# A change to a kernel

A Trainium2 kernel in Tile for eight cores. Each change is traced through the code before it is run; then its result is given, and at the end why.

## The inputs

From the reference program:

~~~python
kernel_name = 'mk_macaron_d1_jaxref_r4_f91575'
~~~

The reference program's inputs, by name, type and shape, before any split over the cores:

~~~text
L0_attn_x: bfloat16 [8, 1024, 256]
L0_attn_W_kv: bfloat16 [256, 64]
L0_attn_g_kv: bfloat16 [64]
L0_attn_W_kdec: bfloat16 [64, 256]
L0_attn_W_vdec: bfloat16 [64, 256]
L0_attn_W_q: bfloat16 [256, 128]
L0_attn_W_qdec: bfloat16 [128, 256]
L0_attn_W_krope: bfloat16 [256, 512]
L0_attn_W_qrope: bfloat16 [128, 512]
L0_attn_W_o: bfloat16 [256, 256]
L0_ffn_W: bfloat16 [256, 256]
L0_ffn_b: bfloat16 [256]
L0_ffn_R: bfloat16 [8, 256]
L0_ffn_A: bfloat16 [8, 16, 256]
L0_ffn_B: bfloat16 [8, 256, 16]
~~~

## The kernel

This version passes the check below.

~~~python
import ml_dtypes
import numpy as np
import concourse.bass as bass
from concourse import mybir
ACT = mybir.ActivationFunctionType
ALU = mybir.AluOpType
AX = mybir.AxisListType
F32 = mybir.dt.float32
BF = mybir.dt.bfloat16
T = 1024
D = 256
NH = 16
NT = 8
QB = 256
NB = 4
E = 8
SCALE = 1.0 / float(np.sqrt(48.0))
REC_LO = 2.0 ** -60
REC_HI = 2.0 ** 60
GROUPS = [list(range(8))]
def input_shard_spec():
    return {"L0_attn_x": (("core_a", "core_b", "hbm"), None, None)}
def _table():
    inv = 1.0 / 10000.0 ** (np.arange(0, 32, 2, dtype=np.float32) / 32)
    fr = np.outer(np.arange(T, dtype=np.float32), inv)
    tab = np.concatenate([np.cos(fr), np.cos(fr), -np.sin(fr), np.sin(fr)], -1)
    return np.ascontiguousarray(
        tab.reshape(NT, 128, 64).transpose(1, 0, 2).reshape(128, NT * 64)
    ).astype(ml_dtypes.bfloat16)
def kernel(tc, ins, outs):
    nc = tc.nc
    V, S, G, SP = nc.vector, nc.scalar, nc.gpsimd, nc.sync
    class Glued:
        prev = None
        def _issue(self, fn, *args, **kw):
            if self.prev is None:
                mm = fn(*args, **kw)
            else:
                with tc.high_priority(offset=2000):
                    mm = fn(*args, **kw)
                tc.add_manual_dep(
                    mm.ins, self.prev.ins.name,
                    mybir.DependencyInfo(
                        mybir.DependencyClass.NoSync, mybir.DependencyReason.SCHED_ONLY
                    ),
                    reason="one step's matmuls stay together",
                )
            self.prev = mm
            return mm
        def matmul(self, *args, **kw):
            return self._issue(nc.tensor.matmul, *args, **kw)
        def transpose(self, *args, **kw):
            return self._issue(nc.tensor.transpose, *args, **kw)
    PE = Glued()
    out = outs[0]
    x = ins["L0_attn_x"]
    g = {k.replace("L0_attn_", "").replace("L0_ffn_", "f"): v for k, v in ins.items()}
    S.preload_act_table_set("natural_log_exp_and_others")
    tab_d = nc.inline_tensor(_table(), name="rope_tab")
    tb_d = nc.inline_tensor(
        np.tile(-4e-6 * np.arange(8, dtype=np.float32), (128, 1)), name="tb_tab"
    )
    from contextlib import ExitStack, nullcontext
    with ExitStack() as es:
        cpool = es.enter_context(tc.sbuf_pool(name="const", bufs=1))
        wpool = es.enter_context(tc.sbuf_pool(name="work", bufs=3))
        ppool = es.enter_context(tc.sbuf_pool(name="probs", bufs=10))
        ps_s = es.enter_context(tc.psum_pool(name="ps_s", bufs=2))
        ps_a = es.enter_context(tc.psum_pool(name="ps_a", bufs=1))
        ps_m = [es.enter_context(tc.psum_pool(name=f"ps_m{i}", bufs=1)) for i in range(3)]
        def ct(shape, dt, name):
            return cpool.tile(shape, dt, name=name)
        def wt(shape, dt, name):
            return wpool.tile(shape, dt, name=name, tag=name)
        held = {}
        spare = [0, 1, 2]
        def mbank(dt):
            i = spare.pop(0)
            t_ = ps_m[i].tile(
                [128, 512 if dt == F32 else 1024], dt, name=f"m{i}", tag=f"m{i}"
            )
            held[id(t_)] = (t_, i)
            return t_
        def sbank(dt):
            t_ = mbank(dt)
            free(t_, False)
            return t_
        ident = ct([128, 128], BF, "ident")
        G.memset(ident[:], 1.0)
        G.affine_select(
            ident[:], ident[:], pattern=[[1, 128]], compare_op=ALU.is_equal,
            fill=0.0, base=0, channel_multiplier=-1,
        )
        x_sb = ct([128, NT, D], BF, "x_sb")
        def load_x(b, eng):
            eng.dma_start(
                out=x_sb[:, 2 * b : 2 * b + 2, :],
                in_=x[0, b * QB : (b + 1) * QB, :].rearrange("(t p) d -> p t d", p=128),
            )
        load_x(0, SP)
        w_ld = ct([128, 2, 256], BF, "w_ld")
        SP.dma_start(out=w_ld[:], in_=g["fW"].rearrange("(c p) d -> p c d", p=128))
        a_ld = ct([128, 256], BF, "a_ld")
        SP.dma_start(out=a_ld[:], in_=g["fA"].rearrange("e r d -> (e r) d"))
        r_ld = ct([8, 256], BF, "r_ld")
        SP.dma_start(out=r_ld[:], in_=g["fR"][:, :])
        load_x(1, SP)
        tb = ct([128, 8], F32, "tb")
        G.dma_start(out=tb[:], in_=tb_d[:])
        b_ld = ct([128, 2, E, 16], BF, "b_ld")
        for c in range(2):
            S.dma_start(
                out=b_ld[:, c, :, :],
                in_=g["fB"][:, c * 128 : (c + 1) * 128, :].rearrange("e p r -> p e r"),
            )
        bias_row = ct([128, 512], BF, "bias_row")
        V.memset(bias_row[:], 0.0)
        SP.dma_start(out=bias_row[0:1, 0:256], in_=g["fb"].rearrange("(o d) -> o d", o=1))
        SP.dma_start(out=bias_row[0:1, 256:512], in_=g["fb"].rearrange("(o d) -> o d", o=1))
        wq = ct([128, 2, 128], BF, "wq")
        SP.dma_start(out=wq[:], in_=g["W_q"].rearrange("(c p) d -> p c d", p=128))
        wkv = ct([128, 2, 64], BF, "wkv")
        SP.dma_start(out=wkv[:], in_=g["W_kv"].rearrange("(c p) d -> p c d", p=128))
        gkv = ct([64, 1], BF, "gkv")
        G.dma_start(out=gkv[:], in_=g["g_kv"].rearrange("(p o) -> p o", o=1))
        wkd_l = ct([64, 512], BF, "wkd_l")
        G.dma_start(out=wkd_l[:, 0:256], in_=g["W_kdec"][:, :])
        G.dma_start(out=wkd_l[:, 256:512], in_=g["W_vdec"][:, :])
        wkr = ct([128, 2, 512], BF, "wkr")
        SP.dma_start(out=wkr[:], in_=g["W_krope"].rearrange("(c p) d -> p c d", p=128))
        tab = ct([128, NT, 64], BF, "tab")
        SP.dma_start(out=tab[:].rearrange("p t d -> p (t d)"), in_=tab_d[:])
        wqr = ct([128, 512], BF, "wqr")
        G.dma_start(out=wqr[:], in_=g["W_qrope"][:, :])
        wqd = ct([128, 256], BF, "wqd")
        G.dma_start(out=wqd[:], in_=g["W_qdec"][:, :])
        load_x(2, SP)
        load_x(3, SP)
        wo = ct([128, 2, 256], BF, "wo")
        SP.dma_start(out=wo[:], in_=g["W_o"].rearrange("(c p) o -> p c o", p=128))
        ones_row = ct([128, 128], BF, "ones_row")
        V.memset(ones_row[:], 0.0)
        V.memset(ones_row[0:1, :], 0.5)
        eps5 = ct([128, 1], F32, "eps5")
        V.memset(eps5[:], 1e-5)
        eps6 = ct([128, 1], F32, "eps6")
        V.memset(eps6[:], 1e-6)
        x1 = ct([128, NT, D], BF, "x1")
        qP = ct([128, 8, T], BF, "qP")
        kP = ct([128, 8, T], BF, "kP")
        gkvf = ct([64, 1], F32, "gkvf")
        G.tensor_copy(gkvf[:], gkv[:])
        vaug = ct([128, NT, NH, 32], BF, "vaug")
        G.memset(vaug[:, :, :, 16:32], 1.0)
        tms = {}
        for nm in "kq":
            for par in range(2):
                t_ = ct([128, 16, 64], BF, f"tm{nm}{par}")
                G.memset(t_[:, :, 48:64], 0.0)
                tms[nm, par] = t_
        kvs = []
        for par in range(2):
            t_ = ct([128, 2, 128], BF, f"kvn{par}")
            G.memset(t_[:, :, 64:128], 0.0)
            kvs.append(t_)
        kvT = ct([128, T], BF, "kvT")
        qcT = ct([128, T], BF, "qcT")
        recs = ct([128, NB, 4, 2, 4], F32, "recs")
        bad_in = ct([128, 8, 8], BF, "bad_in")
        bad_i = ct([1, 1], mybir.dt.int32, "bad_i")
        ones_c = ct([128, 1], BF, "ones_c")
        V.memset(ones_c[:], 1.0)
        banks = [3]
        def need(n=1):
            while banks[0] < n:
                yield 0.1
            banks[0] -= n
        def free(t_, counted=True):
            spare.append(held.pop(id(t_))[1])
            if counted:
                banks[0] += 1
        class Misc:
            pass
        Misc.need, Misc.free, Misc.bank = need, free, mbank
        class Idle:
            @staticmethod
            def need():
                return iter(())
            @staticmethod
            def free(t_):
                pass
            @staticmethod
            def bank(dt):
                t_ = ps_s.tile([128, 2, 512], F32, name="s", tag="s")
                return t_[:, 0, :] if dt == F32 else t_[:, 0, :].bitcast(BF)
        wcat = ct([128, 2, 392], BF, "wcat")
        bT = ct([128, 256], BF, "bT")
        wkd = ct([128, 512], BF, "wkd")
        V.memset(wkd[64:128, :], 0.0)
        def prep_w():
            pts = []
            yield from need(2)
            for c in range(2):
                pt = mbank(BF)
                pts.append(pt)
                for oc in range(2):
                    PE.transpose(
                        pt[:, oc * 128 : oc * 128 + 128],
                        w_ld[:, oc, c * 128 : c * 128 + 128],
                        ident[:],
                    )
                PE.transpose(pt[:, 256:384], a_ld[:, c * 128 : c * 128 + 128], ident[:])
                PE.transpose(
                    pt[:, 384:392], r_ld[:, c * 128 : c * 128 + 128], ident[0:8, 0:8]
                )
            yield 0.6
            for c in range(2):
                S.copy(wcat[:, c, 256:392], pts[c][:, 256:392])
            for c in range(2):
                S.mul(wcat[:, c, 0:256], pts[c][:, 0:256], 0.5)
                free(pts[c])
            yield 0.1
        def prep_b():
            yield from need()
            pt = mbank(BF)
            for oc in range(2):
                PE.transpose(
                    pt[:, oc * 128 : oc * 128 + 128],
                    b_ld[:, oc, :, :].rearrange("p e r -> p (e r)"),
                    ident[:],
                )
            yield 0.5
            S.mul(bT[:], pt[:, 0:256], 0.5)
            free(pt)
            yield 0.1
        def prep_kd():
            G.tensor_scalar_mul(wkd[0:64, :], wkd_l[:], gkvf[:])
            yield 0.1
        def _ix(b, t):
            if isinstance(t, slice):
                return slice(2 * b + t.start, 2 * b + t.stop)
            return 2 * b + t
        def layernorm(xin, res, nt=2, mem=Misc):
            mv = wt([128, nt, 2], F32, f"mv{nt}")
            sts = [wt([128, 6], F32, f"st{t}") for t in range(nt)]
            for t in range(nt):
                V.bn_stats(sts[t][:], xin(t))
            for t in range(nt):
                V.bn_aggr(mv[:, t, :], sts[t][:])
            yield 1.0
            rs = wt([128, nt], F32, f"rs{nt}")
            S.activation(rs[:], mv[:, :, 1], ACT.Ln, bias=eps5[:])
            S.activation(rs[:], rs[:], ACT.Exp, scale=-0.5)
            yield 0.6
            xn = wt([128, nt, D], BF, f"xn{nt}")
            for t in range(nt):
                V.tensor_scalar(
                    xn[:, t, :], xin(t), mv[:, t, 0:1], rs[:, t : t + 1],
                    op0=ALU.subtract, op1=ALU.mult,
                )
            yield 0.6
            yield from mem.need()
            pt = mem.bank(BF)
            ptv = pt[:, 0 : 256 * nt].rearrange("p (t c k) -> p t c k", t=nt, c=2)
            for t in range(nt):
                for c in range(2):
                    PE.transpose(
                        ptv[:, t, c, :], xn[:, t, c * 128 : c * 128 + 128], ident[:]
                    )
            yield 0.6
            xt = wt([128, nt, 2, 128], BF, f"xt{nt}")
            V.tensor_copy(xt[:], ptv)
            mem.free(pt)
            res.append(xt)
            yield 0.45
        def ffn(xin, dst, nt=2, mem=Misc):
            res = []
            yield from layernorm(xin, res, nt, mem)
            xt = res[0]
            yield from mem.need()
            pa = mem.bank(F32)
            hl = pa[:, 0 : 136 * nt].rearrange("p (t c) -> p t c", t=nt)
            pgt = pa[:, 272 : 272 + 64 * nt].bitcast(BF).rearrange("p (t k) -> p t k", t=nt)
            for t in range(nt):
                for c in range(2):
                    PE.matmul(
                        hl[:, t, :], xt[:, t, c, :], wcat[:, c, 256:392],
                        start=(c == 0), stop=(c == 1),
                    )
            yield 0.6
            lg = wt([128, nt, E], F32, f"lg{nt}")
            m8 = wt([128, nt, E], F32, f"m8{nt}")
            V.tensor_tensor(
                lg[:], hl[:, :, 128:136], tb[:].unsqueeze(1).to_broadcast([128, nt, E]),
                op=ALU.add,
            )
            yield 0.2
            for t in range(nt):
                V.max(m8[:, t, :], lg[:, t, :])
            yield 0.25
            d = wt([128, nt, E], F32, f"d{nt}")
            V.tensor_tensor(
                d[:], lg[:], m8[:, :, 0:1].to_broadcast([128, nt, E]), op=ALU.subtract
            )
            yield 0.25
            e = wt([128, nt, E], F32, f"e{nt}")
            em = wt([128, nt, E], F32, f"em{nt}")
            ss = wt([128, nt], F32, f"ss{nt}")
            s2 = wt([128, nt], F32, f"s2{nt}")
            for t in range(nt):
                S.activation(e[:, t, :], d[:, t, :], ACT.Exp, accum_out=ss[:, t : t + 1])
            yield 0.35
            for t in range(nt):
                V.scalar_tensor_tensor(
                    em[:, t, :], lg[:, t, :], m8[:, t, 1:2], e[:, t, :],
                    op0=ALU.is_ge, op1=ALU.mult, accum_out=s2[:, t : t + 1],
                )
            yield 0.2
            V.scalar_tensor_tensor(s2[:], ss[:], 1e-6, s2[:], op0=ALU.mult, op1=ALU.add)
            yield 0.2
            r = wt([128, nt], F32, f"r{nt}")
            V.reciprocal(r[:], s2[:])
            yield 0.2
            gh = wt([128, nt, 128], BF, f"gh{nt}")
            for t in range(nt):
                V.scalar_tensor_tensor(
                    gh[:, t, :].rearrange("p (e r) -> p e r", e=E),
                    hl[:, t, 0:128].rearrange("p (e r) -> p e r", e=E),
                    r[:, t : t + 1],
                    em[:, t, :].unsqueeze(2).to_broadcast([128, E, 16]),
                    op0=ALU.mult, op1=ALU.mult,
                )
            yield from mem.need()
            py = mem.bank(F32)
            PE.matmul(
                py[:, 0 : 256 * nt], ones_row[:], bias_row[:, 0 : 256 * nt],
                start=True, stop=False,
            )
            for t in range(nt):
                for c in range(2):
                    PE.matmul(
                        py[:, t * 256 : t * 256 + 256], xt[:, t, c, :], wcat[:, c, 0:256],
                        start=False, stop=False,
                    )
            yield 0.5
            for t in range(nt):
                PE.transpose(pgt[:, t, :], gh[:, t, :], ident[:])
            yield 0.45
            ghT = wt([128, nt, 128], BF, f"ghT{nt}")
            V.tensor_copy(ghT[:], pgt)
            mem.free(pa)
            yield 0.35
            for t in range(nt):
                PE.matmul(
                    py[:, t * 256 : t * 256 + 256], ghT[:, t, :], bT[:],
                    start=False, stop=(t == nt - 1),
                )
            yield 0.6
            V.tensor_tensor(
                dst, xin(slice(0, nt)),
                py[:, 0 : 256 * nt].rearrange("p (t d) -> p t d", t=nt), op=ALU.add
            )
            mem.free(py)
            yield 0.8
        def rope(b, t, nm, xt):
            early = b < 2
            tt = 2 * b + t
            ts = slice(tt * 128, tt * 128 + 128)
            dstP = kP if nm == "k" else qP
            cosb = tab[:, tt, 0:32].unsqueeze(1).to_broadcast([128, 16, 32])
            sinb = (
                tab[:, tt, 32:64]
                .rearrange("p (s d) -> p s d", s=2)
                .unsqueeze(1)
                .to_broadcast([128, 16, 2, 16])
            )
            cp = S.copy if early else V.tensor_copy
            tm = tms[nm, tt % 2]
            yield from need()
            raw = mbank(F32)
            if nm == "k":
                for c in range(2):
                    PE.matmul(
                        raw[:], xt[:, t, c, :], wkr[:, c, :],
                        start=(c == 0), stop=(c == 1),
                    )
            else:
                PE.matmul(raw[:], qcT[:, ts], wqr[:], start=True, stop=True)
            yield 0.6
            m1 = wt([128, 512], BF, "m1")
            m2 = wt([128, 512], BF, "m2")
            if early:
                rw = wt([128, 512], BF, "rw")
                S.copy(rw[:], raw[:])
                free(raw)
                yield 0.65
            else:
                rw = raw
            V.tensor_tensor(
                m1[:].rearrange("p (h d) -> p h d", d=32),
                rw[:].rearrange("p (h d) -> p h d", d=32),
                cosb, op=ALU.mult,
            )
            V.tensor_tensor(
                m2[:].rearrange("p (h s d) -> p h s d", s=2, d=16),
                rw[:].rearrange("p (h s d) -> p h s d", s=2, d=16)[:, :, ::-1, :],
                sinb, op=ALU.mult,
            )
            if not early:
                free(raw)
            yield from need()
            pc = mbank(F32)
            if nm == "k":
                PE.matmul(pc[:], kvT[:, ts], wkd[:], start=True, stop=True)
            else:
                PE.matmul(pc[:, 0:256], qcT[:, ts], wqd[:], start=True, stop=True)
            yield 1.3
            (V if early else G).tensor_tensor(
                tm[:, :, 0:32],
                m1[:].rearrange("p (h d) -> p h d", d=32),
                m2[:].rearrange("p (h d) -> p h d", d=32),
                op=ALU.add,
            )
            cp(tm[:, :, 32:48], pc[:, 0:256].rearrange("p (h d) -> p h d", d=16))
            if nm == "k":
                cp(
                    vaug[:, tt, :, 0:16],
                    pc[:, 256:512].rearrange("p (h d) -> p h d", d=16),
                )
            free(pc)
            yield (0.6 if early else 1.3)
            yield from need()
            pt = mbank(BF)
            ptv = pt[:].rearrange("p (x k) -> p x k", x=8)
            for p in range(8):
                PE.transpose(
                    ptv[:, p, :],
                    tm[:, 2 * p : 2 * p + 2, :].rearrange("p a e -> p (a e)"),
                    ident[:],
                )
            yield 0.9
            (S.copy if early and nm == "k" else V.tensor_copy)(dstP[:, :, ts], ptv)
            free(pt)
            yield 0.8
        def proj(b):
            early = b < 2
            gapr = 1.3 if early else 2.0
            t0 = b * QB
            tok = slice(t0, t0 + QB)
            res = []
            yield from layernorm(lambda t: x1[:, _ix(b, t), :], res)
            xt = res[0]
            xtv = xt[:].rearrange("p t c k -> p c t k")
            yield from need()
            pq = mbank(F32)
            pk = pq[:, 256:384].rearrange("p (t k) -> p t k", t=2)
            pkt = pq[:, 384:512].bitcast(BF).rearrange("p (t k) -> p t k", t=2)
            for t in range(2):
                for c in range(2):
                    PE.matmul(
                        pk[:, t, :], xt[:, t, c, :], wkv[:, c, :],
                        start=(c == 0), stop=(c == 1),
                    )
            for c in range(2):
                PE.matmul(
                    pq[:, 0:256].rearrange("p (t k) -> p t k", t=2), wq[:, c, :], xtv[:, c],
                    start=(c == 0), stop=(c == 1),
                )
            yield 0.9
            kmv = wt([128, 2, 2], F32, "kmv")
            sts = [wt([128, 6], F32, f"kst{t}") for t in range(2)]
            (S.copy if early else V.tensor_copy)(qcT[:, tok], pq[:, 0:256])
            for t in range(2):
                V.bn_stats(sts[t][:], pk[:, t, :])
            for t in range(2):
                V.bn_aggr(kmv[:, t, :], sts[t][:])
            for i, (nm, t) in enumerate(
                (("q", 0), ("k", 0), ("q", 1), ("k", 1)) if b == NB - 1
                else (("q", 0), ("q", 1), ("k", 0), ("k", 1))
            ):
                spawn(f"r{nm}{b}{t}", rope(b, t, nm, xt), 0.6 + gapr * i)
            yield 0.6
            ms = wt([128, 2], F32, "ms")
            V.tensor_tensor(ms[:], kmv[:, :, 0], kmv[:, :, 0], op=ALU.mult)
            yield 0.2
            V.tensor_tensor(ms[:], ms[:], kmv[:, :, 1], op=ALU.add)
            yield 0.2
            S.activation(ms[:], ms[:], ACT.Ln, bias=eps6[:])
            S.activation(ms[:], ms[:], ACT.Exp, scale=-0.5)
            yield 0.6
            kvn = kvs[b % 2]
            for t in range(2):
                V.tensor_scalar_mul(kvn[:, t, 0:64], pk[:, t, :], ms[:, t : t + 1])
            yield 0.5
            for t in range(2):
                PE.transpose(pkt[:, t, :], kvn[:, t, :], ident[:])
            yield 0.45
            V.tensor_copy(kvT[:, tok], pkt.rearrange("p t k -> p (t k)"))
            free(pq)
            yield 0.3
        LAG = 3
        def attention(b, res):
            att = wt([128, 2, NH, 16], BF, "att")
            res.append(att)
            pend = []
            def av(grp, kb, q0, prv, acc, last):
                for j in range(4):
                    PE.matmul(
                        acc[32 * j : 32 * j + 32, q0:QB],
                        vaug[:, kb, 4 * grp + j, :],
                        prv[:, j % 2, j // 2, :],
                        start=(kb == 0),
                        stop=last,
                        tile_position=(0, 32 * j),
                    )
                if last:
                    spawn(f"nrm{b}{grp}", normalise(grp, acc), 0.35)
            def normalise(grp, acc):
                numb = wt([128, QB], BF, "numb")
                V.tensor_copy(numb[:], acc[:, 0:QB])
                yield 0.5
                pt = acc[:, 256:384].bitcast(BF)
                ptv = pt[:, 0:256].rearrange("p (t j e) -> p t j e", t=2, j=4)
                for t in range(2):
                    PE.transpose(
                        pt[:, t * 128 : t * 128 + 128],
                        numb[:, t * 128 : t * 128 + 128], ident[:],
                    )
                yield 0.4
                rec = recs[:, b, grp]
                V.reciprocal(rec, ptv[:, :, :, 16])
                yield 0.25
                V.tensor_tensor(
                    att[:, :, 4 * grp : 4 * grp + 4, :], ptv[:, :, :, 0:16],
                    rec.unsqueeze(3).to_broadcast([128, 2, 4, 16]), op=ALU.mult,
                )
                yield 0.3
            for grp in range(4):
                acc = ps_a.tile([128, 512], F32, name="acc", tag="acc")
                for kb in range(2 * b + 2):
                    q0 = 128 if kb == 2 * b + 1 else 0
                    w = QB - q0
                    sc = ps_s.tile([128, 2, 512], F32, name="s", tag="s")
                    pr = ppool.tile([128, 2, 512], BF, name="pr", tag="pr")
                    scv = sc[:, :, 0 : 2 * w].rearrange("p a (m q) -> p a m q", m=2)
                    prv = pr[:, :, 0 : 2 * w].rearrange("p a (m q) -> p a m q", m=2)
                    for m in range(2):
                        p = 2 * grp + m
                        for a in range(2):
                            PE.matmul(
                                scv[:, a, m, :],
                                kP[64 * a : 64 * a + 64, p, kb * 128 : kb * 128 + 128],
                                qP[64 * a : 64 * a + 64, p, b * QB + q0 : (b + 1) * QB],
                                start=True, stop=True,
                            )
                    S.activation(prv, scv, ACT.Exp, scale=SCALE)
                    if kb >= 2 * b:
                        mv = prv[:, :, :, 0:128]
                        G.affine_select(
                            mv, mv, pattern=[[0, 2], [0, 2], [1, 128]],
                            compare_op=ALU.is_ge, fill=0.0, base=0,
                            channel_multiplier=-1,
                        )
                    pend.append((grp, kb, q0, prv, acc, kb == 2 * b + 1))
                    PE.prev = None
                    if len(pend) > LAG:
                        av(*pend.pop(0))
                    yield 0.93 if q0 == 0 else 0.5
            while pend:
                av(*pend.pop(0))
                yield 0.35
        def tail_attention(t, res):
            b = NB - 1
            att = ct([128, 1, NH, 16], BF, f"att_t{t}")
            res.append(att)
            pend = []
            nk = 2 * b + t + 1
            qs = slice(b * QB + t * 128, b * QB + t * 128 + 128)
            def av(grp, kbs, prv, acc, first, last):
                for i, kb in enumerate(kbs):
                    for j in range(4):
                        PE.matmul(
                            acc[32 * j : 32 * j + 32, 0:128],
                            vaug[:, kb, 4 * grp + j, :],
                            prv[:, j % 2, j // 2, i, :],
                            start=(first and i == 0),
                            stop=(last and i == len(kbs) - 1),
                            tile_position=(0, 32 * j),
                        )
                if last:
                    spawn(f"nrm{b}{t}{grp}", normalise(grp, acc), 0.3)
            def normalise(grp, acc):
                numb = wt([128, 128], BF, "numb1")
                V.tensor_copy(numb[:], acc[:, 0:128])
                yield 0.4
                pt = acc[:, 256:320].bitcast(BF)
                ptv = pt[:, 0:128].rearrange("p (j e) -> p j e", j=4)
                PE.transpose(pt[:, 0:128], numb[:], ident[:])
                yield 0.4
                rec = recs[:, b, grp, t]
                V.reciprocal(rec, ptv[:, :, 16])
                yield 0.2
                V.tensor_tensor(
                    att[:, 0, 4 * grp : 4 * grp + 4, :], ptv[:, :, 0:16],
                    rec.unsqueeze(2).to_broadcast([128, 4, 16]), op=ALU.mult,
                )
                yield 0.25
            for grp in range(4):
                acc = ps_a.tile([128, 512], F32, name="acc", tag="acc")
                k0s = list(range(0, nk, 2))
                if grp > 0 or t == 1:
                    k0s = k0s[-1:] + k0s[:-1]
                for k0 in k0s:
                    kbs = list(range(k0, min(k0 + 2, nk)))
                    n = len(kbs)
                    sc = ps_s.tile([128, 2, 512], F32, name="s", tag="s")
                    pr = ppool.tile([128, 2, 512], BF, name="pr", tag="pr")
                    scv = sc[:, :, 0 : 256 * n].rearrange("p a (m i q) -> p a m i q", m=2, i=n)
                    prv = pr[:, :, 0 : 256 * n].rearrange("p a (m i q) -> p a m i q", m=2, i=n)
                    with tc.high_priority(offset=60):
                        for m in range(2):
                            p = 2 * grp + m
                            for i, kb in enumerate(kbs):
                                for a in range(2):
                                    PE.matmul(
                                        scv[:, a, m, i, :],
                                        kP[64 * a : 64 * a + 64, p, kb * 128 : kb * 128 + 128],
                                        qP[64 * a : 64 * a + 64, p, qs],
                                        start=True, stop=True,
                                    )
                        S.activation(
                            pr[:, :, 0 : 256 * n], sc[:, :, 0 : 256 * n], ACT.Exp, scale=SCALE
                        )
                    if kbs[-1] == nk - 1:
                        mv = prv[:, :, :, n - 1, :]
                        G.affine_select(
                            mv, mv, pattern=[[0, 2], [0, 2], [1, 128]],
                            compare_op=ALU.is_ge, fill=0.0, base=0,
                            channel_multiplier=-1,
                        )
                    pend.append((grp, kbs, prv, acc, k0 == k0s[0], k0 == k0s[-1]))
                    PE.prev = None
                    if len(pend) > LAG:
                        av(*pend.pop(0))
                    yield 0.93 if n == 2 else 0.5
            while pend:
                av(*pend.pop(0))
                yield 0.35
        parts = [(0, 2), (2, 2), (4, 2), (6, 1), (7, 1)]
        stages = [
            ct([128, 8, nt, D], BF, f"stage{t0}") for t0, nt in parts
        ]
        safe = [
            nc.dram_tensor(f"safe_stage{b}", [8, 128, 2, D], BF)[:].rearrange("r p t d -> p r t d")
            for b in range(NB)
        ]
        NS = len(parts) + 1
        cc = es.enter_context(
            tc.collective(
                replica_groups=GROUPS,
                shared_outs=[s[:] for s in stages] + safe + [bad_in[:]],
                sems=NS + NB + 1,
            )
        )
        def guard():
            okl = wt([128, NB * 32], F32, "okl")
            okr = wt([128, NB * 32], F32, "okr")
            rf = recs[:].rearrange("p b g t j -> p (b g t j)")
            G.tensor_scalar(okl[:], rf, REC_LO, None, op0=ALU.is_ge)
            G.tensor_scalar(okr[:], rf, REC_HI, None, op0=ALU.is_le)
            G.tensor_tensor(okr[:], okl[:], okr[:], op=ALU.mult)
            yield 1.0
            okm = wt([128, 1], F32, "okm")
            V.tensor_reduce(okm[:], okr[:], op=ALU.min, axis=AX.X)
            bad = wt([128, 8], BF, "bad")
            V.tensor_scalar(
                bad[:], okm[:].to_broadcast([128, 8]), 0.5, None, op0=ALU.is_lt
            )
            yield 0.5
            inc = cc.remote_dma_broadcast_einops(
                bad_in[:], bad[:], remote_sem=cc.sems[NS + NB], repeat="R p f -> S p R f"
            )
            cc.wait_inc(cc.sems[NS + NB], inc, acquire=[bad_in[:]])
            yield 3.0
            bm = wt([128, 1], F32, "bm")
            V.tensor_reduce(
                bm[:], bad_in[:].rearrange("p r f -> p (r f)"), op=ALU.max, axis=AX.X
            )
            bmb = wt([128, 1], BF, "bmb")
            V.tensor_copy(bmb[:], bm[:])
            yield 0.3
            yield from need()
            pb_ = mbank(F32)
            PE.matmul(pb_[0:1, 0:1], bmb[:], ones_c[:], start=True, stop=True)
            yield 0.4
            V.tensor_scalar_min(bad_i[:], pb_[0:1, 0:1], 1.0)
            free(pb_)
            yield 0.2
        def safe_attention(b):
            att = wt([128, 2, NH, 16], BF, "att")
            PE.prev = None
            for t in range(2):
                tt = 2 * b + t
                w = tt * 128 + 128
                for h in range(NH):
                    p, r0 = h // 2, 64 * (h % 2)
                    sc = ps_s.tile([128, 2, 512], F32, name="s", tag="s")
                    scf = sc[:].rearrange("p a c -> p (a c)")
                    for c0 in range(0, w, 512):
                        c1 = min(c0 + 512, w)
                        PE.matmul(
                            scf[:, c0:c1],
                            qP[r0 : r0 + 64, p, tt * 128 : tt * 128 + 128],
                            kP[r0 : r0 + 64, p, c0:c1],
                            start=True, stop=True,
                        )
                    ss = fpool.tile([128, T], F32, name="ss_f", tag="ss_f")
                    V.tensor_copy(ss[:, 0:w], scf[:, 0:w])
                    G.affine_select(
                        ss[:, w - 128 : w], ss[:, w - 128 : w], pattern=[[-1, 128]],
                        compare_op=ALU.is_ge, fill=-3e38, base=0, channel_multiplier=1,
                    )
                    mx = fpool.tile([128, 1], F32, name="mx_f", tag="mx_f")
                    V.tensor_reduce(mx[:], ss[:, 0:w], op=ALU.max, axis=AX.X)
                    V.tensor_scalar(
                        ss[:, 0:w], ss[:, 0:w], mx[:], None, op0=ALU.subtract
                    )
                    pq_ = fpool.tile([128, T], BF, name="pq_f", tag="pq_f")
                    S.activation(pq_[:, 0:w], ss[:, 0:w], ACT.Exp, scale=SCALE)
                    pt = sbank(BF)
                    for kb in range(tt + 1):
                        PE.transpose(
                            pt[:, kb * 128 : kb * 128 + 128],
                            pq_[:, kb * 128 : kb * 128 + 128], ident[:],
                        )
                    pT = fpool.tile([128, T], BF, name="pT_f", tag="pT_f")
                    V.tensor_copy(pT[:, 0:w], pt[:, 0:w])
                    pa_ = sbank(F32)
                    for kb in range(tt + 1):
                        PE.matmul(
                            pa_[:, 0:32], pT[:, kb * 128 : kb * 128 + 128],
                            vaug[:, kb, h, :], start=(kb == 0), stop=(kb == tt),
                        )
                    rc = fpool.tile([128, 1], F32, name="rc_f", tag="rc_f")
                    V.reciprocal(rc[:], pa_[:, 16:17])
                    V.tensor_scalar_mul(att[:, t, h, :], pa_[:, 0:16], rc[:])
            return att
        def send(t0, nt, ob, stage, sem, rows=slice(0, 128)):
            if sem < NS:
                dst, pat = stage[rows], "R p t d -> S p R t d"
            else:
                dst, pat = stage.rearrange("p r t d -> r p t d"), "R p t d -> S R p t d"
            inc = cc.remote_dma_broadcast_einops(
                dst, ob[rows], remote_sem=cc.sems[sem], repeat=pat
            )
            cc.wait_inc(cc.sems[sem], inc, acquire=[stage[rows]])
            for t in range(nt):
                SP.dma_start(
                    out=out[
                        :, (t0 + t) * 128 + rows.start : (t0 + t) * 128 + rows.stop, :
                    ].rearrange("r p d -> p r d"),
                    in_=stage[rows, :, t, :],
                )
        def post(t0, nt, res, stage, sem, late=None):
            att = res[0]
            mem = Misc if late is None else Idle
            sfx = f"{t0}_{sem}"
            x2 = ct([128, nt, D], BF, f"x2_{sfx}")
            if late is None:
                yield from need()
                pt = mbank(BF)
                ptv = pt[:, 0 : 256 * nt].rearrange("p (c t k) -> p c t k", c=2, t=nt)
                for t in range(nt):
                    for c in range(2):
                        PE.transpose(
                            ptv[:, c, t, :],
                            att[:, t, 8 * c : 8 * c + 8, :].rearrange("p h d -> p (h d)"),
                            ident[:],
                        )
                yield 0.5
                attT = wt([128, 2, nt, 128], BF, f"attT{nt}")
                V.tensor_copy(attT[:], ptv)
                free(pt)
                yield 0.45
                yield from need()
                po = mbank(F32)
                for t in range(nt):
                    for c in range(2):
                        PE.matmul(
                            po[:, t * 256 : t * 256 + 256], attT[:, c, t, :], wo[:, c, :],
                            start=(c == 0), stop=(c == 1),
                        )
                yield 0.8
            else:
                for c in range(2):
                    m_ = Misc if c == 0 else Idle
                    yield from m_.need()
                    pt = m_.bank(BF)
                    PE.transpose(
                        pt[:, 0:128],
                        att[:, 0, 8 * c : 8 * c + 8, :].rearrange("p h d -> p (h d)"), ident[:],
                    )
                    yield 0.4
                    aT = wt([128, 128], BF, "aT")
                    V.tensor_copy(aT[:], pt[:, 0:128])
                    m_.free(pt)
                    yield 0.35
                    if c == 0:
                        yield from need()
                        po = mbank(F32)
                    PE.matmul(po[:, 0:256], aT[:], wo[:, c, :], start=(c == 0), stop=(c == 1))
                    while c == 0 and not all(p in done for p in late):
                        yield 0.1
                yield 0.6
            V.tensor_tensor(
                x2[:], x1[:, t0 : t0 + nt, :],
                po[:, 0 : 256 * nt].rearrange("p (t d) -> p t d", t=nt), op=ALU.add,
            )
            free(po)
            yield 0.75 if nt == 2 else 0.5
            ob = ct([128, nt, D], BF, f"ob_{sfx}")
            yield from ffn(lambda t: x2[:, t, :], ob[:], nt, mem)
            if late is None:
                send(t0, nt, ob, stage, sem)
            else:
                send(t0, nt, ob, stage, sem, slice(0, 64))
                send(t0, nt, ob, stage, NS - 1, slice(64, 128))
            yield 0.1
        def pre(b):
            yield from ffn(
                lambda t: x_sb[:, _ix(b, t), :], x1[:, 2 * b : 2 * b + 2, :]
            )
            yield from proj(b)
        BOOST = {"nr": 60, "o4": 120}
        live, done, now, seq = [], {}, [0.0], [0]
        def spawn(name, gen, delay, stretch=1.0):
            seq[0] += 1
            live.append([now[0] + delay, seq[0], name, gen, stretch])
        waiting = []
        def after(name, gen, prereq, delay=0.0, stretch=1.0):
            waiting.append((name, gen, prereq, delay, stretch))
        def run():
            while live or waiting:
                for w_ in list(waiting):
                    name, gen, prereq, delay, stretch = w_
                    if all(p in done for p in prereq):
                        waiting.remove(w_)
                        seq[0] += 1
                        t_ = max([done[p] for p in prereq] + [0.0]) + delay
                        live.append([t_, seq[0], name, gen, stretch])
                live.sort(key=lambda e_: (e_[0], e_[1]))
                ent = live[0]
                now[0] = ent[0]
                PE.prev = None
                boost = BOOST.get(ent[2][:2], 0)
                with tc.high_priority(offset=boost) if boost else nullcontext():
                    lat = next(ent[3], None)
                if lat is None:
                    live.remove(ent)
                    done[ent[2]] = ent[0]
                else:
                    ent[0] += lat * ent[4]
        ropes = lambda b: [f"rq{b}0", f"rq{b}1", f"rk{b}0", f"rk{b}1"]
        nrm = lambda b: [f"a{b}"] + [f"nrm{b}{i}" for i in range(4)]
        nrt = lambda t: [f"a3{t}"] + [f"nrm3{t}{i}" for i in range(4)]
        res = [[] for _ in range(NB + 1)]
        with tc.block(schedule_with_timeline_sim=True):
            spawn("p0", pre(0), 2.3)
            spawn("pw", prep_w(), 3.0)
            spawn("pb", prep_b(), 5.2)
            spawn("pk", prep_kd(), 7.0)
            spawn("p1", pre(1), 5.5, 1.4)
            after("a0", attention(0, res[0]), ropes(0))
            after("a1", attention(1, res[1]), ["a0"] + ropes(1))
            after("p2", pre(2), ropes(0), -2.0, 1.0)
            after("a2", attention(2, res[2]), ["a1"] + ropes(2))
            after("p3", pre(3), ropes(2), -1.0, 1.1)
            after("a30", tail_attention(0, res[3]), ["a2", "rq30", "rk30"])
            after("a31", tail_attention(1, res[4]), ["a30"] + ropes(3))
            after("o0", post(0, 2, res[0], stages[0], 0), nrm(0) + ["a1"], 8.0, 1.3)
            after("o1", post(2, 2, res[1], stages[1], 1), nrm(1) + ["a2"], 0.5, 1.3)
            after("o2", post(4, 2, res[2], stages[2], 2), nrm(2) + ["a2"], 4.0, 1.3)
            after("o3", post(6, 1, res[3], stages[3], 3), nrt(0), 0.5, 1.3)
            after(
                "o4",
                post(7, 1, res[4], stages[4], 4, nrt(1)),
                ["a30", "nrm310", "nrm311"], 0.3,
            )
            after("gd", guard(), nrt(0) + nrt(1), 0.2)
            run()
            flag = nc.values_load(
                bad_i[:], min_val=0, max_val=1,
                skip_runtime_bounds_check_because="clamped to 1 just before",
            )
        with tc.If(flag, preferred_fallthrough_block=False):
            with tc.sbuf_pool(name="safe", bufs=2) as fpool:
                for b in range(NB):
                    for _ in post(2 * b, 2, [safe_attention(b)], safe[b], NS + b):
                        pass
~~~

## The check

Each version is built for the chip and then run in the instruction-level simulator with its race detector on. The run must end, and the outputs must be finite and agree with the reference within bounds. A version can fail by a data race, a semaphore race, a deadlock, NaN or inf, wrong values, a read of memory that it has not written, or a refusal by the build. The simulator fills memory that was never written with NaN and refuses most reads of bytes that still belong to an earlier tile. Tile gives a tile its slot at its first write; tiles of one tag take their slots in the order in which the code first writes them, while other ready work may be reordered; a deadlock over slots is found when the kernel is built. The race detector takes semaphore waits and drains, with what follows from them, as order. Queue order serves between TensorE's matmuls and transposes, except in the row-tile case below; on another engine it does not order a compute instruction's write after an earlier compute instruction's read, whatever the distance. It also counts as data races, when nothing orders them, two engines on one PSUM bank and 32-partition quadrant, reads included; two matmuls from different row tiles of one tiling mode into one bank and quadrant; and two Pool instructions in which different Q7 cores both read or both write the same 16 partitions, the cores being counted from each operand's start partition. A wait on an engine's compute instruction covers its earlier compute instructions. Most reads of SBUF or PSUM bytes last written under another tensor's name are refused, padding included.

## Change 1, to the kernel above

~~~diff
--- before.py
+++ after.py
@@ -168,6 +168,10 @@
         recs = ct([128, NB, 4, 2, 4], F32, "recs")
         bad_in = ct([128, 8, 8], BF, "bad_in")
         bad_i = ct([1, 1], mybir.dt.int32, "bad_i")
+        zeros = ct([128, 128], BF, "zeros")
+        V.memset(zeros[:], 0.0)
+        mean_w = ct([128, 128], BF, "mean_w")
+        V.memset(mean_w[:], 1.0 / D)
         ones_c = ct([128, 1], BF, "ones_c")
         V.memset(ones_c[:], 1.0)
         banks = [3]
@@ -194,6 +198,8 @@
                 t_ = ps_s.tile([128, 2, 512], F32, name="s", tag="s")
                 return t_[:, 0, :] if dt == F32 else t_[:, 0, :].bitcast(BF)
         wcat = ct([128, 2, 392], BF, "wcat")
+        wcc = ct([128, 2, 392], BF, "wcc")
+        hb = ct([128, D], F32, "hb")
         bT = ct([128, 256], BF, "bT")
         wkd = ct([128, 512], BF, "wkd")
         V.memset(wkd[64:128, :], 0.0)
@@ -233,6 +239,22 @@
             S.mul(bT[:], pt[:, 0:256], 0.5)
             free(pt)
             yield 0.1
+        def prep_c():
+            yield from need(2)
+            pm = mbank(F32)
+            for c in range(2):
+                PE.matmul(
+                    pm[:, 0:392], mean_w[:], wcat[:, c, :], start=(c == 0), stop=(c == 1)
+                )
+            ph = mbank(F32)
+            PE.matmul(ph[:, 0:256], ones_row[:], bias_row[:, 0:256], start=True, stop=True)
+            yield 0.6
+            for c in range(2):
+                V.tensor_tensor(wcc[:, c, :], wcat[:, c, :], pm[:, 0:392], op=ALU.subtract)
+            free(pm)
+            V.tensor_copy(hb[:], ph[:, 0:256])
+            free(ph)
+            yield 0.1
         def prep_kd():
             G.tensor_scalar_mul(wkd[0:64, :], wkd_l[:], gkvf[:])
             yield 0.1
@@ -362,6 +384,144 @@
             )
             mem.free(py)
             yield 0.8
+        def ffn_c(x2, dst, nt, mem):
+            cp = V.tensor_copy if mem is Misc else S.copy
+            xb = wt([128, nt, D], F32, f"xb{nt}")
+            G.tensor_tensor(
+                xb[:], x2[:], hb[:].unsqueeze(1).to_broadcast([128, nt, D]), op=ALU.add
+            )
+            yield from mem.need()
+            pt = mem.bank(BF)
+            ptv = pt[:, 0 : 256 * nt].rearrange("p (t c k) -> p t c k", t=nt, c=2)
+            for t in range(nt):
+                for c in range(2):
+                    PE.transpose(
+                        ptv[:, t, c, :], x2[:, t, c * 128 : c * 128 + 128], ident[:]
+                    )
+            mv = wt([128, nt, 2], F32, f"mv{nt}")
+            sts = [wt([128, 6], F32, f"st{t}") for t in range(nt)]
+            for t in range(nt):
+                V.bn_stats(sts[t][:], x2[:, t, :])
+            yield 0.5
+            xt = wt([128, nt, 2, 128], BF, f"xt{nt}")
+            cp(xt[:], ptv)
+            mem.free(pt)
+            for t in range(nt):
+                V.bn_aggr(mv[:, t, :], sts[t][:])
+            yield 0.4
+            rs = wt([128, nt], F32, f"rs{nt}")
+            S.activation(rs[:], mv[:, :, 1], ACT.Ln, bias=eps5[:])
+            S.activation(rs[:], rs[:], ACT.Exp, scale=-0.5)
+            yield from mem.need()
+            pa = mem.bank(F32)
+            hl = pa[:, 0 : 136 * nt].rearrange("p (t c) -> p t c", t=nt)
+            pgt = pa[:, 272 : 272 + 64 * nt].bitcast(BF).rearrange("p (t k) -> p t k", t=nt)
+            for t in range(nt):
+                for c in range(2):
+                    PE.matmul(
+                        hl[:, t, :], xt[:, t, c, :], wcc[:, c, 256:392],
+                        start=(c == 0), stop=(c == 1),
+                    )
+            yield 0.6
+            lg = wt([128, nt, E], F32, f"lg{nt}")
+            m8 = wt([128, nt, E], F32, f"m8{nt}")
+            for t in range(nt):
+                V.scalar_tensor_tensor(
+                    lg[:, t, :], hl[:, t, 128:136], rs[:, t : t + 1], tb[:],
+                    op0=ALU.mult, op1=ALU.add,
+                )
+            yield 0.2
+            for t in range(nt):
+                V.max(m8[:, t, :], lg[:, t, :])
+            yield 0.25
+            d = wt([128, nt, E], F32, f"d{nt}")
+            V.tensor_tensor(
+                d[:], lg[:], m8[:, :, 0:1].to_broadcast([128, nt, E]), op=ALU.subtract
+            )
+            yield 0.25
+            e = wt([128, nt, E], F32, f"e{nt}")
+            em = wt([128, nt, E], F32, f"em{nt}")
+            ss = wt([128, nt], F32, f"ss{nt}")
+            s2 = wt([128, nt], F32, f"s2{nt}")
+            for t in range(nt):
+                S.activation(e[:, t, :], d[:, t, :], ACT.Exp, accum_out=ss[:, t : t + 1])
+            yield from mem.need()
+            py = mem.bank(F32)
+            if nt == 2:
+                PE.matmul(
+                    py[:], zeros[:], bias_row[:], start=True, stop=False,
+                )
+            for t in range(nt):
+                for c in range(2):
+                    PE.matmul(
+                        py[:, t * 256 : t * 256 + 256], xt[:, t, c, :], wcc[:, c, 0:256],
+                        start=(nt == 1 and c == 0), stop=(nt == 1 and c == 1),
+                    )
+            yield 0.35
+            for t in range(nt):
+                V.scalar_tensor_tensor(
+                    em[:, t, :], lg[:, t, :], m8[:, t, 1:2], e[:, t, :],
+                    op0=ALU.is_ge, op1=ALU.mult, accum_out=s2[:, t : t + 1],
+                )
+            yield 0.2
+            r = wt([128, nt], F32, f"r{nt}")
+            gh = wt([128, nt, 128], BF, f"gh{nt}")
+            if nt == 2:
+                V.scalar_tensor_tensor(s2[:], ss[:], 1e-6, s2[:], op0=ALU.mult, op1=ALU.add)
+                yield 0.2
+                V.reciprocal(r[:], s2[:])
+                yield 0.2
+                for t in range(nt):
+                    V.scalar_tensor_tensor(
+                        gh[:, t, :].rearrange("p (e r) -> p e r", e=E),
+                        hl[:, t, 0:128].rearrange("p (e r) -> p e r", e=E),
+                        r[:, t : t + 1],
+                        em[:, t, :].unsqueeze(2).to_broadcast([128, E, 16]),
+                        op0=ALU.mult, op1=ALU.mult,
+                    )
+            else:
+                V.tensor_tensor(
+                    gh[:, 0, :].rearrange("p (e r) -> p e r", e=E),
+                    hl[:, 0, 0:128].rearrange("p (e r) -> p e r", e=E),
+                    em[:, 0, :].unsqueeze(2).to_broadcast([128, E, 16]),
+                    op=ALU.mult,
+                )
+                V.scalar_tensor_tensor(s2[:], ss[:], 1e-6, s2[:], op0=ALU.mult, op1=ALU.add)
+            yield 0.45
+            for t in range(nt):
+                PE.transpose(pgt[:, t, :], gh[:, t, :], ident[:])
+            if nt == 1:
+                V.reciprocal(r[:], s2[:])
+            yield 0.4
+            ghT = wt([128, nt, 128], BF, f"ghT{nt}")
+            cp(ghT[:], pgt)
+            mem.free(pa)
+            if nt == 1:
+                V.tensor_tensor(r[:], r[:], rs[:], op=ALU.mult)
+                V.scalar_tensor_tensor(
+                    xb[:, 0, :], py[:, 0:256], rs[:], xb[:, 0, :], op0=ALU.mult, op1=ALU.add
+                )
+            yield 0.35
+            if nt == 2:
+                for t in range(nt):
+                    PE.matmul(
+                        py[:, t * 256 : t * 256 + 256], ghT[:, t, :], bT[:],
+                        start=False, stop=(t == nt - 1),
+                    )
+                yield 0.6
+                for t in range(nt):
+                    V.scalar_tensor_tensor(
+                        dst[:, t, :], py[:, t * 256 : t * 256 + 256], rs[:, t : t + 1],
+                        xb[:, t, :], op0=ALU.mult, op1=ALU.add,
+                    )
+            else:
+                PE.matmul(py[:, 256:512], ghT[:, 0, :], bT[:], start=True, stop=True)
+                yield 0.5
+                V.scalar_tensor_tensor(
+                    dst[:, 0, :], py[:, 256:512], r[:], xb[:, 0, :], op0=ALU.mult, op1=ALU.add
+                )
+            mem.free(py)
+            yield 0.8 if nt == 2 else 0.45
         def rope(b, t, nm, xt):
             early = b < 2
             tt = 2 * b + t
@@ -817,9 +977,9 @@
                 po[:, 0 : 256 * nt].rearrange("p (t d) -> p t d", t=nt), op=ALU.add,
             )
             free(po)
-            yield 0.75 if nt == 2 else 0.5
+            yield 0.75 if nt == 2 else 0.45
             ob = ct([128, nt, D], BF, f"ob_{sfx}")
-            yield from ffn(lambda t: x2[:, t, :], ob[:], nt, mem)
+            yield from ffn_c(x2, ob, nt, mem)
             if late is None:
                 send(t0, nt, ob, stage, sem)
             else:
@@ -869,6 +1029,7 @@
             spawn("pw", prep_w(), 3.0)
             spawn("pb", prep_b(), 5.2)
             spawn("pk", prep_kd(), 7.0)
+            spawn("pc", prep_c(), 30.0)
             spawn("p1", pre(1), 5.5, 1.4)
             after("a0", attention(0, res[0]), ropes(0))
             after("a1", attention(1, res[1]), ["a0"] + ropes(1))
~~~

### Trace

1. The hunks in order.
 - Constants: `zeros` and `mean_w`, [128,128] BF, set by `V.memset`.
 - `wcc` [128,2,392] BF and `hb` [128,256] F32, pool `const`.
 - `prep_c`: takes two `m{i}` banks, writes `wcc` and `hb`.
 - `ffn_c`: new tags `xb2`/`xb1` in `work`; it uses `pt`, `pa`, `py` from `mem`, and the existing tags `xt`, `mv`, `st`, `rs`, `lg`, `gh`, `ghT` and so on.
 - `post`: a yield changes, and `ffn` becomes `ffn_c(x2, ob, nt, mem)`, also in the safe branch.
 - `spawn("pc", prep_c(), 30.0)`.

2. Algebra. `mean_w` is 1/256, and the two matmuls over c sum all 256 rows of `wcat`, so `pm` holds the column mean on every partition and `wcc` is the centred weight. Then x2·wcc = (x2−mean)·W. `ones_row` has 0.5 in row 0 only, so `hb` is half the bias on every partition. For nt=2, `py` holds x2·wcc plus raw gh·bT, and `rs` multiplies both at the end. For nt=1, `py[:, 0:256]` takes `rs`, and `py[:, 256:512]` takes `r*rs`. Logits are `hl*rs + tb`. All of this equals the old formula.

3. PSUM bits. In nt=2, `zeros` with `bias_row` (finite, zeroed before its DMA) writes 0 over all 512 columns with start=True; the later matmuls add. In nt=1 the second start=True on columns 256:512 clears bits for the whole bank, not data, by the Trainium skill's PSUM page. Columns 0:256 were already complete, and nothing accumulates there again. The vector read of 0:256 and the later matmul share a bank, and Tile orders same-bank pairs of two engines. This closes.

4. Is `wcc` traced before its first read? Hand clock: `p0` starts at 2.3; the ropes of block 0 end near 24, `a0` near 31, `a1` near 45, so `o0` cannot begin before about 53, and `ffn_c` comes later still. `prep_c` polls from 30 and needs two of three banks together. Ropes 2 end near 46, and `p3`'s layernorm takes one bank, so a free pair exists well before 53. It holds nothing while polling and frees both banks, so it adds no hold-and-wait. `wcat` was written by `prep_w` near 3.6. Closes on these estimates.

5. Engine legality. `G.tensor_tensor` reads `x2` and `hb` and writes `xb`, all SBUF. `V.tensor_tensor(wcc, wcat, pm)` has one PSUM input; each `scalar_tensor_tensor` has one PSUM tensor (`hl` or `py`) with SBUF others. `S.copy` from PSUM to SBUF is legal. The transposes of `x2` write BF to a BF bank view.

6. Space: the diff adds zeros 256 + mean_w 256 + wcc 1568 + hb 1024 = 3104 B, and `xb2` 2048 + `xb1` 1024 at three bufs = 9216 B. `ffn` is now called only with nt=2, so `xn1` goes (512 × 3 = 1536 B). Net +10784 B. Does it fit? `const` in bytes, small tiles padded to 32:
 - Loads and tables, ident to ones_row: 256+4096+1024+512+512+32+512+1024+512+256+32+1024+2048+1024+1024+512+1024+256 = 15680; eps 64.
 - x1 4096, qP and kP 32768, gkvf 32, vaug 8192, four tm 8192, two kvn 1024, kvT and qcT 4096, recs 512, bad_in 128, bad_i and ones_c 64: running total 74848.
 - wcat 1568, bT 512, wkd 1024, two att_t 1024: 78976.
 - stages 3×8192 + 2×4096 = 32768: 111744.
 - x2 and ob in the main path 4096 + 4096; in the safe path, under names `x2_{t0}_{sem}` with new sems, 4 × 2048: 128128.
 - New constants 3104: 131232.

7. `probs`: 10 × 2048 = 20480, giving 151712. `work`, per buf: xn2 1024, xt2 1024, xt1 512, gh 512+256, ghT 512+256, m1, m2, rw 3072, att 1024, numb 512, numb1 256, okl and okr 1024, attT2 1024, aT 256, xb 3072 = 14336. Small tags: mv 64, st 64, rs 64, lg, m8, d, e, em 480, ss and s2 128, r 64, kmv and kst 96, ms 32, okm, bad, bm, bmb 128 = 1120. 15456 × 3 = 46368, giving 198080.

8. The pool `safe` opens inside the `If` while `const`, `work` and `probs` are still held by the ExitStack. ss_f 4096 + pq_f 2048 + pT_f 2048 + mx_f and rc_f 64 = 8256, × 2 = 16512. Total 214592 B.

9. Against the limit: the Trainium skill's SBUF page gives 224 KiB active less 16 KiB of descriptor scratch, about 208 KiB = 212992 B. The total exceeds it by 1600 B. Could the padding be the difference? Unpadded small tiles save about 422 × 3 in `work`, 172 in `const` and 112 in `safe`, some 1550 B, leaving about 213042, still 50 B over. Before the change the total was 203808, inside by 9184 B; the growth of 10784 is larger than that room. Tiles with few partitions, such as `r_ld` and `wkd_l`, still take their bytes on all partitions, so nothing is regained there.

10. Could the slots be shared over time? `const` gives each name its own slot with bufs=1 and the pool stays open, so `stage` and `x_sb` are not returned before `safe` opens. The printed code has no earlier close.

11. Weighing: values, PSUM groups, operand rules and the order of `wcc` hold. The one fault found is space: with `xb2` and `xb1` at three bufs, the `safe` pool on top should not fit in 208 KiB. The margin is thin, and it rests on the stated scratch size, but it would be met at the build before anything runs. Forecast: refusal for lack of SBUF.

Verdict before the run: the build refuses it (chance of passing: 22 in 100).

### Result

The version was refused by the build.

~~~text
ValueError: Not enough space for pool "safe" with 16.125 kb per partition, max_allocated=0 in MemoryType.SB. There was 12.90625 kb per partition left
Pool allocated at kernel.py:1149
~~~

## Trying a fix

Steps 8 and 9 found it: pool "safe" asks 16.125 kb (16512 B), but 12.90625 kb (13216 B) remain, 3296 B short, because `xb2`/`xb1` hold 9216 B in `work`. One buffer in `safe` halves its request; its tiles are used one head after another.

~~~diff
--- before.py
+++ after.py
@@ -1055,5 +1055,5 @@
             )
         with tc.If(flag, preferred_fallthrough_block=False):
-            with tc.sbuf_pool(name="safe", bufs=2) as fpool:
+            with tc.sbuf_pool(name="safe", bufs=1) as fpool:
                 for b in range(NB):
                     for _ in post(2 * b, 2, [safe_attention(b)], safe[b], NS + b):
~~~

The pool now asks 8256 B, 8.0625 kb, inside 12.90625 kb with 4960 B over. In `safe_attention` every `_f` tile has its last use before the next head writes its tag, so one slot cannot deadlock. The main path is untouched. The refusal came after `run()`, so bank polling already ended. What remains is a hidden fault in `ffn_c`, mainly top-2 choices moved by rounding of the centred weights; this weighs little. Chance of passing: 86 in 100.

The patched version passed the check.

The run confirms that the one-slot pool fits and that no later fault shows in the check; it was not run on a chip. It does not test the fallback's values apart from the rest. The patch cures the fault by lowering the demand and gives up the double buffering of `safe`. Another place, untested, is `xb2` and `xb1`: one shared tag in its own pool with two buffers would free 5120 B.

## Why change 1 failed

The rule that decides comes from the message: a nested pool must fit in what the open pools leave, here `const`, `work` and `probs`, held by the `ExitStack` while the `If` is traced. The Trainium skill's SBUF page gives the budget, about 208 KiB. Before the change 24000 B were left at this point, by the message and step 6's growth of 10784 B, and that room of 7488 B beyond the demand protected these lines.

On a chip. The build refuses this version, so no program exists and nothing reaches a chip.

The trace in hindsight. Steps 6 to 9 decided it, by the real cause. Step 7 is false in its total, "giving 198080": it omits `attT1`, which `post(6, 1, ...)` makes with `late=None`, 512 B at three bufs, 1536 B. With it the sum is 199616. Step 8's "Total 214592 B" becomes 216128. Step 9's "exceeds it by 1600 B" should be 3296 by the message, "the total was 203808" should be 205344, and "inside by 9184 B" should be 7488; "still 50 B over" rests on the same short total. Against 212992, 160 B of the message's figure stay unexplained by the printed lines.

Step 5's "each `scalar_tensor_tensor` has one PSUM tensor" is too wide: those that write `em` and `s2` read only SBUF, which is legal too.

The message's figure for `safe` agrees with the total padded to 32 B, so step 9's unpadded doubt falls. Step 4's clock was an estimate; the patched version keeps those lines and passes, which settles its doubt for the check and bears out steps 2 and 3 and the legality in step 5 there.

To carry over. When a change adds constants and multi-buffered work tiles, add up every open pool at the point where the last nested pool opens, including a fallback branch's pool. List each tag that a shape-dependent name creates, such as `attT{nt}` for both values of `nt`.
